# A change to a kernel

A Trainium2 kernel in Tile. Each change is traced through the code before it is run; then its result is given, and at the end why.

## The inputs

From the reference program:

~~~python
kernel_name = 'mk_cond_seq_d4_seqx_r4_e9a80c'
~~~

The reference program's inputs, by name, type and shape:

~~~text
x: float32 [4, 512, 288]
cond_1152: float32 [4, 288]
L0_cond_w_adaln: float32 [288, 1728]
L0_cond_b_adaln: float32 [1728]
L0_cond_w_qkv: float32 [288, 864]
L0_cond_b_qkv: float32 [864]
L0_cond_w_proj: float32 [288, 288]
L0_cond_b_proj: float32 [288]
L0_cond_w_gate: float32 [288, 4]
L0_cond_w1: float32 [4, 288, 1152]
L0_cond_b1: float32 [4, 1152]
L0_cond_w2: float32 [4, 1152, 288]
L0_cond_b2: float32 [4, 288]
L1_cond_W_qkv: float32 [288, 864]
L1_cond_b_qkv: float32 [864]
L1_cond_W_proj: float32 [288, 288]
L1_cond_b_proj: float32 [288]
L1_cond_W_fc1: float32 [288, 1152]
L1_cond_b_fc1: float32 [1152]
L1_cond_W_fc2: float32 [1152, 288]
L1_cond_b_fc2: float32 [288]
L1_cond_W_ada: float32 [288, 1728]
L1_cond_b_ada: float32 [1728]
L2_cond_P: float32 [288, 64]
L2_cond_W: float32 [2016, 288]
L2_cond_b: float32 [2016]
L3_cond_ln1_w: float32 [288]
L3_cond_ln1_b: float32 [288]
L3_cond_wq: float32 [288, 288]
L3_cond_wk: float32 [288, 288]
L3_cond_wv: float32 [288, 288]
L3_cond_wo: float32 [288, 288]
L3_cond_wo_b: float32 [288]
L3_cond_ln2_w: float32 [288]
L3_cond_ln2_b: float32 [288]
L3_cond_fc1_w: float32 [288, 1152]
L3_cond_fc1_b: float32 [1152]
L3_cond_fc2_w: float32 [1152, 288]
L3_cond_fc2_b: float32 [288]
L3_cond_ada_w: float32 [288, 1728]
L3_cond_ada_b: float32 [1728]
~~~

## The kernel

This version passes the check below. Parts that the changes do not touch are left out, as marked.

~~~python
from contextlib import ExitStack
import concourse.bass as bass
import concourse.tile as tile
from concourse import mybir
from concourse.masks import make_identity
from concourse._compat import with_exitstack
F32 = mybir.dt.float32
AF = mybir.ActivationFunctionType
ALU = mybir.AluOpType
AX = mybir.AxisListType
PSUM = bass.MemoryType.PSUM
B, T, C = 4, 512, 288
P = 128
NT = T // P
KC, CP = 3, 96
MC, RR = 2, 32
CR = (MC + 1) * P
# ... lines 18 to 20 left out
NF = FF // P
FW = 3
E = 4
RK = 64
NSQ = 16
NTAYLOR = 8
WR = 256
TINY = 1e-37
@with_exitstack
def kernel_body(ctx: ExitStack, tc: tile.TileContext, a: dict, out: bass.AP):
# ... lines 31 to 41 stand in the diff
        return bank("de", name)
    last = [None]
    def mm(*args, **kwargs):
        ins = nc.tensor.matmul(*args, **kwargs).ins
        if last[0] is not None:
            tc.add_manual_dep(
                ins,
                last[0].name,
                mybir.DependencyInfo(mybir.DependencyClass.NoSync, mybir.DependencyReason.DATA),
                reason="order",
            )
        last[0] = ins
    ident = cst.tile([P, P], F32, tag="ident", name="ident")
    make_identity(nc, ident)
    mhalf = cst.tile([P, NT], F32, tag="mhalf", name="mhalf")
    nc.gpsimd.memset(mhalf, -0.5)
    phalf = cst.tile([RK, 1], F32, tag="phalf", name="phalf")
    nc.gpsimd.memset(phalf, 0.5)
    sel = cst.tile([P, GH, DP], F32, tag="sel", name="sel")
    for i in range(GH):
# ... lines 62 to 70 stand in the diff
        nc.vector.memset(earlier[:, e, 0:e], 1.0)
    maxima = []
    for n in range(2):
        m = cst.tile([P, NT, NG * DP], F32, tag=f"max{n}", name=f"max{n}")
        nc.gpsimd.memset(m, 0.0)
# ... lines 76 to 88 stand in the diff
            n = min(P - f % P, CP - f % CP)
            nc.sync.dma_start(
                dst[f % P : f % P + n, f // P], src[f % CP : f % CP + n, f // CP]
            )
            f += n
    def remainder(dst, src, rows):
        for r in rows:
            nc.sync.dma_start(dst[r * RR : (r + 1) * RR], src[CP - RR : CP, KC - 1])
    def features(dst, src):
        full_chunks(dst, src)
        remainder(dst[:, MC], src, range(P // RR))
    def rows_of(t, c, r, cols):
        rows = slice(0, P) if c < MC else slice(r * RR, (r + 1) * RR)
        return t[rows, c, cols]
    def attention_weights(l):
        w = {}
        w["qk"] = wt.tile([P, MC, 2 * NG * P], F32, tag="wqk", name=f"wqk{l}")
        w["qkr"] = wt.tile([2 * RR, NG * P], F32, tag="wqkr", name=f"wqkr{l}")
        w["v"] = wt.tile([P, MC + 1, C], F32, tag="wv", name=f"wv{l}")
        w["p"] = wt.tile([P, NG, C], F32, tag="wp", name=f"wp{l}")
        w["bqk"] = wt.tile([P, 2 * NG], F32, tag="bqk", name=f"bqk{l}")
# ... lines 110 to 113 left out
        features(w["v"], a[f"wv{l}"])
        if f"bv{l}" in a:
            w["bv"] = wt.tile([P, C], F32, tag="bv", name=f"bv{l}")
            nc.sync.dma_start(w["bv"], a[f"bv{l}"].partition_broadcast(P))
        nc.sync.dma_start(w["p"], a[f"wp{l}"])
        return w
    def mlp_weights(l, e, pool=wt):
        w1 = []
        w2 = pool.tile([P, NF, C], F32, tag="w2", name=f"w2_{l}_{e}", bufs=1)
        b1 = wt.tile([P, NF], F32, tag="b1", name=f"b1_{l}_{e}", bufs=2)
        nc.sync.dma_start(b1, a[f"b1_{l}"][e])
        for n in range(NF // FW):
            t = wt.tile([P, MC + 1, FW * P], F32, tag="w1", name=f"w1_{l}_{e}_{n}", bufs=4)
            features(t, a[f"w1_{l}"][e, n])
            w1.append(t)
        nc.sync.dma_start(w2, a[f"w2_{l}"][e])
        return w1, b1, w2
    def repeated(copy, dst, src):
        copy(
            dst[:, MC * P : CR].rearrange("p (r f) -> p r f", f=RR),
            src[:, MC * P : C].unsqueeze(1).to_broadcast([dst.shape[0], P // RR, RR]),
# ... lines 135 to 197 stand in the diff
            for t in range(NT):
                mm(
                    ps[0:n, t * P : (t + 1) * P],
                    lhsT=src[:, t, kc * n : (kc + 1) * n],
                    rhs=ident,
                    is_transpose=True,
# ... lines 204 to 206 left out
            evacuate(dst[:, kc, :], ps[0:n, :], kc)
            yield T // 2
    def standardized(pool, l, i, b, eps):
        name = f"ln{l}_{i}_{b}"
        st = small.tile([P, NT, 6], F32, tag="st", name=f"{name}st")
        mv = small.tile([P, NT, 2], F32, tag="mv", name=f"{name}mv")
        ve = small.tile([P, NT], F32, tag="ve", name=f"{name}ve")
        rstd = small.tile([P, NT], F32, tag="rstd", name=f"{name}rstd")
# ... lines 215 to 217 left out
        nc.vector.tensor_scalar_add(ve, mv[:, :, 1], eps)
        nc.gpsimd.tensor_tensor(rstd, ve, mhalf, ALU.pow)
        xn = pool.tile([P, NT, CR], F32, tag="xn", name=f"{name}xn", bufs=1)
        for t in range(NT):
            def one(o, i):
                nc.vector.tensor_scalar(
                    o, i, mv[:, t, 0:1], rstd[:, t : t + 1], ALU.subtract, ALU.mult
                )
            one(xn[:, t, 0 : MC * P], x[:, b * NT + t, 0 : MC * P])
            repeated(one, xn[:, t, :], x[:, b * NT + t, :])
        return xn
    def laid(xn, hT, l, i, b, mod):
        def evacuate(o, ps, kc):
            nc.scalar.activation(
# ... lines 232 to 234 left out
                bias=mod[:, 2 * i, kc, b : b + 1],
                scale=mod[:, 2 * i + 1, kc, b : b + 1],
            )
        yield from transposed(xn, hT, f"ln{l}_{i}_{b}t", evacuate)
    def normed(pool, l, i, b, mod, eps, bufs=2):
        hT = pool.tile([P, MC + 1, T], F32, tag="hT", name=f"ln{l}_{i}_{b}hT", bufs=bufs)
# ... lines 241 to 253 stand in the diff
    uT = cst.tile([RK, C], F32, tag="uT", name="uT")
    heads = cst.tile([RK, RK], F32, tag="heads", name="heads")
    coefs = cst.tile([RK, RK], F32, tag="coefs", name="coefs")
# ... lines 257 to 272 stand in the diff
        w = small.tile([RK, 1], F32, tag="w", name=f"w_{k}")
        nc.vector.tensor_tensor_reduce(
            out=junk[:, 0 : C - k],
            in0=m[:, k:C],
            in1=v[:, 0 : C - k],
            scale=1.0,
            scalar=0.0,
            op0=ALU.mult,
            op1=ALU.add,
# ... lines 282 to 284 left out
    def apply(k, m, v, w):
        nc.vector.scalar_tensor_tensor(
            m[:, k:C], v[:, 0 : C - k], w, m[:, k:C], ALU.mult, ALU.add
        )
    def subspace():
# ... lines 290 to 292 left out
            in_=below,
            compare_op=ALU.is_gt,
            fill=0.0,
            base=0,
            pattern=[[-1, RK]],
            channel_multiplier=1,
# ... lines 299 to 310 stand in the diff
                junk[:, 0 : C - k - 1], v[:, 1 : C - k], AF.Square, accum_out=rest
            )
            nc.vector.scalar_tensor_tensor(n2, v[:, 0:1], v[:, 0:1], rest, ALU.mult, ALU.add)
            nc.gpsimd.tensor_tensor(nrm, n2, phalf, ALU.pow)
            nc.vector.tensor_scalar(sgn, v[:, 0:1], 0.0, 2.0, ALU.is_ge, ALU.mult)
            yield
            sn, den, rden = one("sn"), one("den"), one("rden")
            c, hd = coefs[:, k : k + 1], heads[:, k : k + 1]
            nc.vector.scalar_tensor_tensor(sn, sgn, -1.0, nrm, ALU.add, ALU.mult)
# ... lines 320 to 322 left out
            nc.vector.reciprocal(rden, den)
            nc.vector.scalar_tensor_tensor(c, rest, 0.0, rden, ALU.is_gt, ALU.mult)
            nc.vector.tensor_copy(v[:, 0:1], hd)
            w = dots(k, pT, v)
            w2 = one("w2")
            nc.vector.scalar_tensor_tensor(
# ... lines 329 to 338 stand in the diff
            nc.vector.scalar_tensor_tensor(
                w2, w, -1.0, coefs[:, k : k + 1], ALU.mult, ALU.mult
            )
            apply(k, uT, v, w2)
            yield
    dram = ctx.enter_context(tc.tile_pool(name="dram", bufs=1, space=bass.MemoryType.DRAM))
    def exponential():
        flat = dram.tile([B, RK * RK], F32, tag="flat", name="flat")
        for n in range(RK * RK // WR):
            cols = slice(n * WR, (n + 1) * WR)
            piece = stream.tile([CP, KC, C], F32, tag="st", name=f"wr_{n}")
# ... lines 350 to 360 stand in the diff
                )
            vs = bgp.tile([B, WR], F32, tag="rv", name=f"rv_{n}")
            nc.vector.tensor_add(vs, ps[0:B, 0:WR], bias)
            nc.sync.dma_start(flat[:, cols], vs)
            yield
# ... lines 366 to 372 stand in the diff
            nc.tensor.transpose(ps[:, b, :], up[:, b, :], ident[0:RK, 0:RK])
        s = bgp.tile([RK, B, RK], F32, tag="s", name="skew", bufs=1)
        ns = bgp.tile([RK, B, RK], F32, tag="ns", name="nskew", bufs=1)
        nc.vector.tensor_sub(s, up, ps[:, 0:B, :])
        nc.vector.tensor_scalar_mul(ns, s, -(2.0**-NSQ))
        nc.vector.tensor_scalar_mul(s, s, 2.0**-NSQ)
        yield
        m = s
        for k in range(NTAYLOR, 1, -1):
# ... lines 382 to 386 left out
            m2 = bgp.tile([RK, B, RK], F32, tag="m", name=f"m_{k}")
            nc.vector.scalar_tensor_tensor(m2, ps[:, 0:B, :], 1.0 / k, s, ALU.mult, ALU.add)
            m = m2
            yield
        ps = psb("psm")
        for b in range(B):
            nc.tensor.transpose(ps[:, b, :], m[:, b, :], ident[0:RK, 0:RK])
        nc.vector.tensor_copy(ef[:, 0:B, :], m)
        nc.vector.tensor_copy(ef[:, B : 2 * B, :], ps[:, 0:B, :])
        yield
        for k in range(NSQ):
# ... lines 398 to 404 left out
                    stop=True,
                )
            nc.vector.scalar_tensor_tensor(ef, ef, 2.0, ps, ALU.mult, ALU.add)
            yield
    def rotation():
# ... lines 410 to 416 stand in the diff
                    lhsT=uT[:, kc * CP : (kc + 1) * CP],
                    rhs=ef[:, b, :],
                    start=True,
                    stop=True,
                )
            nc.vector.tensor_copy(
                ue[:, b, :, :],
# ... lines 424 to 431 stand in the diff
            pool = es.enter_context(tc.tile_pool(name=name, bufs=2))
            hTs, xns, vs, qks, avs, raws, oTs, gbs = {}, {}, {}, {}, {}, {}, {}, {}
            def activations(b):
                hTs[b] = pool.tile([P, MC + 1, T], F32, tag="hT", name=f"{name}hT{b}")
                yield from laid(xns.pop(b), hTs[b], l, 0, b, mod)
            def values(b, t0):
# ... lines 438 to 441 left out
                ps = [bank("de", f"{name}psv{b}_{t0 + n}") for n in range(2)]
                def product(n, c):
                    q = slice((t0 + n) * P, (t0 + n + 1) * P)
                    mm(
                        ps[n][:, 0:C],
                        lhsT=rows_of(hTs[b], c, n, q),
                        rhs=rows_of(w["v"], c, n, slice(0, C)),
                        start=(c == MC),
                        stop=(c == MC - 1),
                    )
                for n in range(2):
                    product(n, MC)
                yield C
                for n in range(2):
                    for c in range(MC):
                        product(n, c)
                        yield C
# ... lines 459 to 465 left out
            def queries_and_keys(r):
                b, g = groups[r]
                ps = [bank("de", f"{name}psqk{r}_{s}") for s in range(2)]
                for s in range(2):
                    rows = slice(s * RR, (s + 1) * RR)
                    mm(
                        ps[s],
                        lhsT=w["qkr"][rows, g * P : (g + 1) * P],
                        rhs=hTs[b][rows, MC, :],
                        start=True,
                        stop=False,
                    )
                yield T
                for s in range(2):
                    j = s * NG + g
                    for c in range(MC):
                        mm(
                            ps[s],
                            lhsT=w["qk"][:, c, j * P : (j + 1) * P],
                            rhs=hTs[b][:, c, :],
                            start=False,
                            stop=(c == MC - 1),
                        )
                        yield T
                    t = pool.tile([P, T], F32, tag=f"qk{s}", name=f"{name}qk{r}_{s}", bufs=3)
                    nc.scalar.activation(t, ps[s], AF.Identity, bias=w["bqk"][:, j : j + 1])
                    qks[r, s] = t
            def heads_rows(i):
                return slice(i * DP, (i + 1) * DP)
            def row_max(r, t, i):
                m = maxima[r % 2].rearrange("p t (h d) -> p t h d", d=DP)
                ps = bank("sc", f"{name}m{r}_{t}_{i}")
                mm(
# ... lines 499 to 505 left out
            def weight(r, t, i):
                ps = bank("sc", f"{name}s{r}_{t}_{i}")
                mm(
                    ps,
                    lhsT=qks[r, 1][heads_rows(i), t * P : (t + 1) * P],
                    rhs=qks[r, 0][heads_rows(i), :],
# ... lines 512 to 518 stand in the diff
                for n in (2 * half, 2 * half + 1):
                    if new is not None:
                        row_max(new, t, n)
                    if old is not None:
                        i = (n + 2) % GH
                        ps[i] = weight(old, t, i)
            def sums(r, t, ps):
                b, g = groups[r]
                if t == 0:
                    avs[r] = bank("av", f"{name}av{r}")
                for i in (2, 3, 0, 1):
                    mm(
# ... lines 531 to 536 left out
                if t == NT - 1:
                    raws[r] = pool.tile([P, T], F32, tag="raw", name=f"{name}raw{r}")
                    nc.scalar.copy(raws[r], avs.pop(r))
            def shift(r):
                ps = misc(f"{name}sh{r}")
                m = maxima[r % 2]
                for t in range(NT):
                    mm(
                        ps[:, t * P : (t + 1) * P],
                        lhsT=m[:, t, :],
                        rhs=ident,
                        is_transpose=True,
# ... lines 549 to 553 left out
            def normalize(r):
                b, g = groups[r]
                raw = raws.pop(r)
                ps = misc(f"{name}den{r}")
                mm(ps, lhsT=sel.rearrange("p h d -> p (h d)"), rhs=raw, start=True, stop=True)
                yield T
                oT = pool.tile([P, T], F32, tag="oT", name=f"{name}oT{r}", bufs=6)
                rec = pool.tile([P, T], F32, tag="rec", name=f"{name}rec{r}")
                for t in range(NT):
                    q = slice(t * P, (t + 1) * P)
# ... lines 564 to 566 left out
            def project(b, t):
                if t == 0:
                    gbs[b] = gate_of(pool, l, 0, b, gate)
                ps = bank("de", f"{name}pp{b}_{t}")
                for g in range(NG):
                    mm(
# ... lines 573 to 575 left out
                        start=(g == 0),
                        stop=(g == NG - 1),
                    )
                    yield C
                add_gated(pool, ps[:, 0:C], gbs[b], b * NT + t, f"{name}r{b}_{t}")
# ... lines 581 to 590 stand in the diff
                if g == 1 and b + 1 < B:
                    jobs.append((KC * T // 2, activations(b + 1)))
                if g >= 2 and b + 1 < B:
                    jobs.append(((2 * MC + 1) * C, values(b + 1, 2 * (g - 2))))
                for gap, t in ((3, 0), (3, 1), (4, 2), (4, 3)):
                    if r >= NG + gap - 1 and (r - gap) % NG == NG - 1 and (r - gap) // NG < B:
                        jobs.append((NG * C, project((r - gap) // NG, t)))
                return jobs
            def run(jobs, done, until):
                while jobs and done + T // 3 < until:
                    got = next(jobs[0][1], None)
                    if got is None:
                        jobs.pop(0)
# ... lines 604 to 606 left out
            xns[0] = standardized(pool, l, 0, 0, eps)
            first = [activations(0), queries_and_keys(0), values(0, 0), values(0, 2)]
            for job in first:
                for _ in job:
                    pass
            for r in range(len(groups) + 4):
                new = r if r < len(groups) else None
                old = r - 1 if 0 <= r - 1 < len(groups) else None
                jobs = others(r)
                before = [0, 0, T, 0, T, 0, T, 0] if old is not None else [0] * (2 * NT)
                part = (sum(n for n, _ in jobs) + sum(before)) / (2 * NT)
                done, until, late = 0, 0, None
                for t in range(NT):
                    ps = {}
                    for half in range(2):
                        quad(new, old, t, half, ps)
                        until += part - before[2 * t + half]
                        if half == 0 and late is not None:
# ... lines 625 to 632 stand in the diff
                if late is not None:
                    sums(old, NT - 1, late)
    def add_gated(pool, y, g, tt, name):
# ... lines 636 to 643 stand in the diff
                ps = bank("de", f"{name}o{i}_{t}")
                for f in range(NF):
                    mm(
                        ps[:, 0:C],
                        lhsT=hm[:, f, t * P : (t + 1) * P],
                        rhs=w2[:, f, :],
# ... lines 650 to 655 stand in the diff
            while jobs and n > 0:
                if next(jobs[0][1], end) is end:
                    jobs.pop(0)
                else:
                    jobs[0][2] -= 1
                    n -= 1
        end = object()
        chunks = [(i, f) for i in range(items) for f in range(NF)]
        for k in range(0, len(chunks), 4):
            ps = []
            for r, (i, f) in enumerate(chunks[k : k + 4]):
                if f == 0:
                    while jobs and jobs[0][0] <= i - 2:
                        run(1)
                    its[i] = ready(i)
                    hms[i] = pool.tile([P, NF, T], F32, tag="hm", name=f"{name}hm{i}")
                ps.append(bank("sc", f"{name}h{i}_{f}"))
            for r, (i, f) in enumerate(chunks[k : k + 4]):
                hT, w1 = its[i][0:2]
                mm(
                    ps[r],
                    lhsT=rows_of(w1[f // FW], MC, r, slice(f % FW * P, (f % FW + 1) * P)),
                    rhs=rows_of(hT, MC, r, slice(0, T)),
# ... lines 679 to 681 left out
            for r, (i, f) in enumerate(chunks[k : k + 4]):
                hT, w1, b1, _, func = its[i]
                for c in range(MC):
                    mm(
                        ps[r],
                        lhsT=w1[f // FW][:, c, f % FW * P : (f % FW + 1) * P],
                        rhs=hT[:, c, :],
# ... lines 689 to 694 stand in the diff
            if prepare is not None:
                prepare(k // 4)
            if jobs:
                left = max(1, NF * (jobs[0][0] + 2) // 4 - k // 4)
                run(-(-jobs[0][2] // left))
        run(len(chunks) * NT)
    def mlp(l, weights, mod, gate, eps, func, store):
        w1, b1, w2 = weights
        name = f"f{l}"
        with ExitStack() as es:
            pool = es.enter_context(tc.tile_pool(name=name, bufs=2))
            b2 = wt.tile([P, C], F32, tag="b2", name=f"{name}b2")
            nc.sync.dma_start(b2, a[f"b2_{l}"].partition_broadcast(P))
            hTs, gbs, xns = {0: normed(pool, l, 1, 0, mod, eps)}, {}, {}
            def ready(b):
                gbs[b] = gate_of(pool, l, 1, b, gate)
                return hTs.pop(b), w1, b1, w2, func
            def prepare(k):
# ... lines 713 to 715 left out
                if n not in xns and n not in hTs:
                    xns[n] = standardized(pool, l, 1, n, eps)
                elif n in xns and xns[n] is not None:
                    hTs[n] = pool.tile([P, MC + 1, T], F32, tag="hT", name=f"{name}hT{n}")
                    for _ in laid(xns[n], hTs[n], l, 1, n, mod):
                        pass
                    xns[n] = None
            def contract(b, t, ps):
                tt = b * NT + t
                y = pool.tile([P, C], F32, tag="y", name=f"{name}y{b}_{t}", bufs=3)
                nc.vector.tensor_add(y, ps, b2)
                add_gated(pool, y, gbs[b], tt, f"{name}r{b}_{t}")
                if store:
                    nc.sync.dma_start(out[b, t * P : (t + 1) * P, :], x[:, tt, :])
            feed_forward(pool, name, B, ready, contract, prepare)
    def experts(l, weights, mod, gate, eps):
        name = f"e{l}"
# ... lines 733 to 802 stand in the diff
        def four(n):
            return small.tile(shape, F32, tag=n, name=f"{name}{n}", bufs=2)
        ahead, tie = four("ahead"), four("tie")
        other = lg.unsqueeze(2).to_broadcast(shape)
        own = lg.unsqueeze(3).to_broadcast(shape)
        nc.vector.tensor_tensor(ahead, other, own, ALU.is_gt)
        nc.vector.tensor_tensor(tie, other, own, ALU.is_equal)
        nc.vector.tensor_mul(tie, tie, earlier.unsqueeze(1).to_broadcast(shape))
        nc.vector.tensor_add(ahead, ahead, tie)
        rank = small.tile([P, NT, E], F32, tag="rank", name=f"{name}rank", bufs=2)
        nc.vector.tensor_reduce(rank, ahead, AX.X, ALU.add)
        top = small.tile([P, NT], F32, tag="top", name=f"{name}top", bufs=2)
        nc.vector.tensor_reduce(top, lg, AX.X, ALU.max)
        p = small.tile([P, NT, E], F32, tag="pe", name=f"{name}pe", bufs=2)
        nc.vector.tensor_sub(p, lg, top.unsqueeze(2).to_broadcast([P, NT, E]))
        nc.scalar.activation(p, p, AF.Exp)
        nc.vector.scalar_tensor_tensor(p, rank, 2.0, p, ALU.is_lt, ALU.mult)
        s = small.tile([P, NT], F32, tag="se", name=f"{name}se", bufs=2)
        nc.vector.tensor_reduce(s, p, AX.X, ALU.add)
        nc.vector.reciprocal(s, s)
        nc.vector.tensor_mul(cw, p, s.unsqueeze(2).to_broadcast([P, NT, E]))
    def rotate():
        with ExitStack() as es:
            pool = es.enter_context(tc.tile_pool(name="rot", bufs=2))
            for b in range(B):
                xT = pool.tile([CP, KC, T], F32, tag="xT", name=f"xT{b}")
                for _ in transposed(
# ... lines 830 to 832 left out
                    lambda o, ps, kc: nc.scalar.copy(o, ps),
                    CP,
                ):
                    pass
                ps = misc(f"rw{b}")
                for kc in range(KC):
                    nc.tensor.matmul(
                        ps[0:RK, :],
                        lhsT=ue[:, b, kc, :],
                        rhs=xT[:, kc, :],
                        start=(kc == 0),
                        stop=(kc == KC - 1),
                    )
                wT = pool.tile([RK, T], F32, tag="wT", name=f"wT{b}")
                nc.scalar.copy(wT, ps[0:RK, :])
                for t in range(NT):
                    ps = misc(f"rd{b}_{t}")
                    nc.tensor.matmul(
                        ps[:, 0:C], lhsT=wT[:, t * P : (t + 1) * P], rhs=uT, start=True, stop=True
                    )
# ... lines 853 to 879 stand in the diff
    return np.ascontiguousarray(w.reshape(KC, CP, -1).transpose(1, 0, 2))
def _heads(w):
    import numpy as np
    o = np.zeros((w.shape[0], H, DP), w.dtype)
    o[:, :, :D] = w.reshape(w.shape[0], H, D)
    return o.reshape(w.shape[0], H * DP)
def _layout(i):
    import numpy as np
    a = {"x": i["x"], "cT": _chunks(i["cond_1152"].T)}
    def attention(l, wq, wk, wv, bq, bk, wp, bp):
        a[f"wqk{l}"] = _chunks(np.concatenate([_heads(wq), _heads(wk)], 1))
        a[f"wv{l}"] = _chunks(wv)
        b = np.zeros((2, H, DP), np.float32)
        if bq is not None:
            b[0, :, :D] = bq.reshape(H, D)
            b[1, :, :D] = bk.reshape(H, D)
        b[1, :, D] = 1.0
        a[f"bqk{l}"] = np.ascontiguousarray(b.reshape(2 * NG, P).T)
        p = np.zeros((H, DP, C), wp.dtype)
        p[:, :D] = wp.reshape(H, D, C)
        p[0, D] = bp
        a[f"wp{l}"] = np.ascontiguousarray(p.reshape(NG, P, C).transpose(1, 0, 2))
    def ada(l, w, b):
        a[f"ada{l}"] = np.stack([_chunks(w[:, j * C : (j + 1) * C]) for j in range(6)])
        a[f"adab{l}"] = np.ascontiguousarray(b.reshape(6, KC, CP).transpose(2, 0, 1))
        a[f"adag{l}"] = np.ascontiguousarray(b.reshape(6, C)[2::3])
    def mlp(l, w1, b1, w2, b2):
        w1 = w1.reshape(-1, KC, CP, NF // FW, FW * P).transpose(0, 3, 2, 1, 4)
# ... lines 908 to 910 left out
        a[f"b2_{l}"] = b2
    for l, q in ((0, "L0_cond_"), (1, "L1_cond_")):
# ... lines 913 to 915 left out
        cut = [slice(n * C, (n + 1) * C) for n in range(3)]
        attention(
# ... lines 918 to 923 left out
    a["wgate"] = _chunks(i["L0_cond_w_gate"])
# ... lines 925 to 927 left out
    a["pT"] = np.ascontiguousarray(i["L2_cond_P"].T)
    iu, ju = np.triu_indices(RK, k=1)
    w = np.zeros((C, RK, RK), np.float32)
    w[:, iu, ju] = i["L2_cond_W"].T
    w = _chunks(w.reshape(C, RK * RK))
    a["wrot"] = np.ascontiguousarray(w.reshape(CP, KC, -1, WR).transpose(2, 0, 1, 3))
# ... lines 934 to 959 left out
~~~

## The check

Each version is built for the chip and then run in the instruction-level simulator with its race detector on. The run must end, and the outputs must be finite and agree with the reference within bounds. A version can fail by a data race, a semaphore race, a deadlock, NaN or inf, wrong values, a read of memory that it has not written, or a refusal by the build. The simulator fills memory that was never written with NaN and refuses most reads of bytes that still belong to an earlier tile. Tile gives a tile its slot at its first write; tiles of one tag take their slots in the order in which the code first writes them, while other ready work may be reordered; a deadlock over slots is found when the kernel is built. The race detector takes semaphore waits and drains, with what follows from them, as order. Queue order serves between TensorE's matmuls and transposes, except in the row-tile case below; on another engine it does not order a compute instruction's write after an earlier compute instruction's read, whatever the distance. It also counts as data races, when nothing orders them, two engines on one PSUM bank and 32-partition quadrant, reads included; two matmuls from different row tiles of one tiling mode into one bank and quadrant; and two Pool instructions in which different Q7 cores both read or both write the same 16 partitions, the cores being counted from each operand's start partition. A wait on an engine's compute instruction covers its earlier compute instructions. Most reads of SBUF or PSUM bytes last written under another tensor's name are refused, padding included.

## Change 1, to the kernel above

~~~diff
--- before.py
+++ after.py
@@ -31,11 +31,11 @@
     nc = tc.nc
     cst = ctx.enter_context(tc.tile_pool(name="cst", bufs=1))
     wt = ctx.enter_context(tc.tile_pool(name="wt", bufs=1))
-    stream = ctx.enter_context(tc.tile_pool(name="stream", bufs=2))
+    stream = ctx.enter_context(tc.tile_pool(name="stream", bufs=3))
     bgp = ctx.enter_context(tc.tile_pool(name="bgp", bufs=2))
     small = ctx.enter_context(tc.tile_pool(name="small", bufs=4))
     psum = ctx.enter_context(tc.tile_pool(name="psum", bufs=1, space=PSUM))
-    banks = {"sc": 4, "de": 2, "av": 1, "bg": 1}
+    banks = {"sc": 4, "de": 3, "av": 1}
     def bank(tag, name):
         return psum.tile([P, 512], F32, tag=tag, name=name, bufs=banks[tag])
     def misc(name):
@@ -62,9 +62,6 @@
         nc.vector.tensor_copy(
             sel[:, i, :], ident[:, i * DP + D : i * DP + D + 1].to_broadcast([P, DP])
         )
-    pick = cst.tile([B, B, P], F32, tag="pick", name="pick")
-    for b in range(B):
-        nc.vector.tensor_copy(pick[:, b, :], ident[0:B, b : b + 1].to_broadcast([B, P]))
     earlier = cst.tile([P, E, E], F32, tag="earlier", name="earlier")
     nc.vector.memset(earlier, 0.0)
     for e in range(1, E):
@@ -76,13 +73,13 @@
         maxima.append(m)
     cT = cst.tile([CP, KC, B], F32, tag="cT", name="cT")
     nc.sync.dma_start(cT, a["cT"])
-    siluT = cst.tile([CP, KC, B], F32, tag="siluT", name="siluT")
-    nc.scalar.activation(siluT, cT, AF.Silu)
+    siluT = cst.tile([CP, KC, RR], F32, tag="siluT", name="siluT")
+    nc.gpsimd.memset(siluT, 0.0)
+    nc.scalar.activation(siluT[:, :, 0:B], cT, AF.Silu)
     x = cst.tile([P, B * NT, C], F32, tag="x", name="x")
     def load_x(b):
-        nc.sync.dma_start(
-            x[:, b * NT : (b + 1) * NT, :], a["x"][b].rearrange("(t p) c -> p t c", p=P)
-        )
+        for t in range(NT):
+            nc.sync.dma_start(x[:, b * NT + t, :], a["x"][b, t * P : (t + 1) * P, :])
     def full_chunks(dst, src):
         f = 0
         while f < MC * P:
@@ -135,63 +132,71 @@
         )
     def modulation(l):
         bias = wt.tile([P, MC + 1, 6], F32, tag="adab", name=f"adab{l}", bufs=2)
-        features(bias, a[f"adab{l}"].rearrange("p j k -> p k j"))
         mod = wt.tile([P, 4, MC + 1, B], F32, tag="mod", name=f"mod{l}", bufs=2)
         gate = wt.tile([B, 2, C], F32, tag="gate", name=f"gate{l}", bufs=2)
-        nc.sync.dma_start(gate, a[f"adag{l}"].partition_broadcast(B))
-        for i in range(2):
-            rows = small.tile([B, 2, CR], F32, tag="rows", name=f"rows{l}_{i}", bufs=1)
+        def half(i):
+            pieces = []
             for n in range(3):
                 piece = stream.tile([CP, KC, C], F32, tag="st", name=f"ada{l}_{i}_{n}")
                 nc.sync.dma_start(piece, a[f"ada{l}"][3 * i + n])
-                ps = misc(f"psada{l}_{i}_{n}")
-                for kc in range(KC):
+                pieces.append(piece)
+            if i == 0:
+                features(bias, a[f"adab{l}"].rearrange("p j k -> p k j"))
+                nc.sync.dma_start(gate, a[f"adag{l}"].partition_broadcast(B))
+            yield
+            ps = misc(f"psada{l}_{i}")
+            for kc in range(KC):
+                for n in range(3):
+                    q = (n + 1) % 3
                     nc.tensor.matmul(
-                        ps[0:B, 0:C],
+                        ps[q * RR : (q + 1) * RR, 0:C],
                         lhsT=siluT[:, kc, :],
-                        rhs=piece[:, kc, :],
+                        rhs=pieces[n][:, kc, :],
                         start=(kc == 0),
                         stop=(kc == KC - 1),
                     )
-                if n == 2:
-                    nc.vector.tensor_add(gate[:, i, :], gate[:, i, :], ps[0:B, 0:C])
-                else:
-                    nc.vector.tensor_copy(rows[:, n, 0 : MC * P], ps[0:B, 0 : MC * P])
-                    repeated(nc.scalar.copy, rows[:, n, :], ps[0:B, :])
-                if n == 1:
-                    ps = misc(f"psmod{l}_{i}")
-                    for m in range(2 * (MC + 1)):
-                        nc.tensor.transpose(
-                            ps[:, m * B : (m + 1) * B],
-                            rows[:, m // (MC + 1), m % (MC + 1) * P : (m % (MC + 1) + 1) * P],
-                            ident[0:B, 0:B],
-                        )
-                    nc.vector.tensor_add(
-                        mod[:, 2 * i : 2 * i + 2, :, :],
-                        ps[:, 0 : 2 * (MC + 1) * B].rearrange(
-                            "p (n m b) -> p n m b", n=2, b=B
-                        ),
-                        bias[:, :, 3 * i : 3 * i + 2]
-                        .rearrange("p m n -> p n m")
-                        .unsqueeze(3)
-                        .to_broadcast([P, 2, MC + 1, B]),
-                    )
-                    nc.vector.tensor_scalar_add(
-                        mod[:, 2 * i + 1, :, :], mod[:, 2 * i + 1, :, :], 1.0
-                    )
-        if f"lnw{l}" in a:
-            shape = [P, MC + 1, B]
-            lnw = wt.tile([P, MC + 1, 2], F32, tag="lnw", name=f"lnw{l}")
-            lnb = wt.tile([P, MC + 1, 2], F32, tag="lnb", name=f"lnb{l}")
-            features(lnw, a[f"lnw{l}"].rearrange("p i k -> p k i"))
-            features(lnb, a[f"lnb{l}"].rearrange("p i k -> p k i"))
-            for i in range(2):
-                sh, sc = mod[:, 2 * i, :, :], mod[:, 2 * i + 1, :, :]
+            nc.vector.tensor_add(gate[:, i, :], gate[:, i, :], ps[0:B, 0:C])
+            rows = small.tile([P, CR], F32, tag="rows", name=f"rows{l}_{i}", bufs=1)
+            for q in (1, 2):
+                r = slice(q * RR, (q + 1) * RR)
+                nc.vector.tensor_copy(rows[r, 0 : MC * P], ps[r, 0 : MC * P])
+                repeated(nc.scalar.copy, rows[r, :], ps[r, :])
+            yield
+            ps = misc(f"psmod{l}_{i}")
+            for c in range(MC + 1):
+                for q in (1, 2):
+                    r = slice(q * RR, (q + 1) * RR)
+                    m = (q - 1) * (MC + 1) + c
+                    nc.tensor.transpose(
+                        ps[:, m * RR : (m + 1) * RR], rows[r, c * P : (c + 1) * P], ident[r, r]
+                    )
+            nc.vector.tensor_add(
+                mod[:, 2 * i : 2 * i + 2, :, :],
+                ps[:, 0 : 2 * (MC + 1) * RR].rearrange("p (n m b) -> p n m b", n=2, b=RR)[
+                    :, :, :, 0:B
+                ],
+                bias[:, :, 3 * i : 3 * i + 2]
+                .rearrange("p m n -> p n m")
+                .unsqueeze(3)
+                .to_broadcast([P, 2, MC + 1, B]),
+            )
+            sh, sc = mod[:, 2 * i, :, :], mod[:, 2 * i + 1, :, :]
+            nc.vector.tensor_scalar_add(sc, sc, 1.0)
+            if f"lnw{l}" in a:
+                shape = [P, MC + 1, B]
+                lnw = wt.tile([P, MC + 1, 2], F32, tag="lnw", name=f"lnw{l}_{i}")
+                lnb = wt.tile([P, MC + 1, 2], F32, tag="lnb", name=f"lnb{l}_{i}")
+                features(lnw, a[f"lnw{l}"].rearrange("p i k -> p k i"))
+                features(lnb, a[f"lnb{l}"].rearrange("p i k -> p k i"))
                 t = small.tile(shape, F32, tag="lnt", name=f"lnt{l}_{i}", bufs=2)
                 nc.vector.tensor_mul(t, sc, lnb[:, :, i : i + 1].to_broadcast(shape))
                 nc.vector.tensor_add(sh, sh, t)
                 nc.vector.tensor_mul(sc, sc, lnw[:, :, i : i + 1].to_broadcast(shape))
-        return mod, gate
+            yield
+        def work():
+            for i in range(2):
+                yield from half(i)
+        return mod, gate, work()
     def transposed(src, dst, name, evacuate, n=P):
         for kc in range(KC):
             ps = misc(f"{name}_{kc}")
@@ -241,13 +246,11 @@
         for _ in laid(standardized(pool, l, i, b, eps), hT, l, i, b, mod):
             pass
         return hT
+    def spread(row, n):
+        return row.unsqueeze(1).to_broadcast([1, n, row.shape[1]])
     def gate_of(pool, l, i, b, gate):
-        ps = misc(f"psg{l}_{i}_{b}")
-        nc.tensor.matmul(
-            ps[:, 0:C], lhsT=pick[:, b, :], rhs=gate[:, i, :], start=True, stop=True
-        )
         g = pool.tile([P, C], F32, tag="g", name=f"g{l}_{i}_{b}")
-        nc.scalar.copy(g, ps[:, 0:C])
+        nc.sync.dma_start(g, spread(gate[b : b + 1, i, :], P))
         return g
     pT = cst.tile([RK, C], F32, tag="pT", name="pT")
     nc.sync.dma_start(pT, a["pT"])
@@ -257,16 +260,9 @@
     below = cst.tile([RK, RK], F32, tag="below", name="below")
     ue = cst.tile([CP, B, KC, RK], F32, tag="ue", name="ue")
     ef = cst.tile([RK, 2 * B, RK], F32, tag="ef", name="ef")
-    def reflector(k, ps):
-        nc.tensor.matmul(
-            ps[0:RK, 0 : C - k],
-            lhsT=ident[0:RK, k : k + 1].to_broadcast([RK, RK]),
-            rhs=pT[:, k:C],
-            start=True,
-            stop=True,
-        )
-        v = bgp.tile([RK, C], F32, tag="v", name=f"v_{k}")
-        nc.scalar.copy(v[:, 0 : C - k], ps[0:RK, 0 : C - k])
+    def reflector(n, k):
+        v = bgp.tile([RK, C], F32, tag="v", name=f"{n}_{k}", bufs=3)
+        nc.sync.dma_start(v[:, 0 : C - k], spread(pT[k : k + 1, k:C], RK))
         return v
     def dots(k, m, v):
         junk = bgp.tile([RK, C], F32, tag="junk", name=f"junk_{k}", bufs=1)
@@ -299,12 +295,11 @@
         )
         nc.gpsimd.memset(uT, 0.0)
         nc.gpsimd.tensor_copy(uT[:, 0:RK], ident[0:RK, 0:RK])
+        v = reflector("v", 0)
         yield
         for k in range(RK):
             def one(n):
                 return small.tile([RK, 1], F32, tag=n, name=f"{n}_{k}")
-            ps = bank("bg", f"qr_{k}")
-            v = reflector(k, ps)
             junk = bgp.tile([RK, C], F32, tag="junk2", name=f"sq_{k}", bufs=1)
             rest, n2, nrm, sgn = one("rest"), one("n2"), one("nrm"), one("sgn")
             nc.scalar.activation(
@@ -329,10 +324,15 @@
                 w2, w, c, below[:, k : k + 1], ALU.mult, ALU.mult
             )
             apply(k, pT, v, w2)
+            if k < RK - 1:
+                v = reflector("v", k + 1)
             yield
+        ahead = [reflector("u", RK - 1)]
+        yield
         for k in range(RK - 1, -1, -1):
-            ps = bank("bg", f"qb_{k}")
-            v = reflector(k, ps)
+            v = ahead.pop()
+            if k > 0:
+                ahead.append(reflector("u", k - 1))
             nc.vector.tensor_copy(v[:, 0:1], heads[:, k : k + 1])
             w = dots(k, uT, v)
             w2 = small.tile([RK, 1], F32, tag="w2", name=f"w2b_{k}")
@@ -350,11 +350,11 @@
             nc.sync.dma_start(piece[:, :, 0:WR], a["wrot"][n])
             bias = bgp.tile([B, WR], F32, tag="rbias", name=f"rb_{n}")
             nc.sync.dma_start(bias, a["brot"][:, cols].partition_broadcast(B))
-            ps = bank("bg", f"psr_{n}")
+            ps = bank("de", f"psr_{n}")
             for kc in range(KC):
                 nc.tensor.matmul(
                     ps[0:B, 0:WR],
-                    lhsT=siluT[:, kc, :],
+                    lhsT=siluT[:, kc, 0:B],
                     rhs=piece[:, kc, 0:WR],
                     start=(kc == 0),
                     stop=(kc == KC - 1),
@@ -366,7 +366,7 @@
         up = bgp.tile([RK, B, RK], F32, tag="up", name="up", bufs=1)
         nc.sync.dma_start(up, flat.rearrange("b (i j) -> i b j", j=RK))
         def psb(n):
-            ps = bank("bg", n)
+            ps = bank("de", n)
             return ps[0:RK, :].rearrange("p (m j) -> p m j", j=RK)
         ps = psb("psup")
         for b in range(B):
@@ -410,7 +410,7 @@
         yield from subspace()
         yield from exponential()
         for b in range(B):
-            ps = bank("bg", f"psue_{b}")
+            ps = bank("de", f"psue_{b}")
             for kc in range(KC):
                 nc.tensor.matmul(
                     ps[0:CP, kc * RK : (kc + 1) * RK],
@@ -424,8 +424,11 @@
                 ps[0:CP, 0 : KC * RK].rearrange("p (k j) -> p k j", j=RK),
             )
             yield
-    beside = rotation()
-    def attention(l, w, mod, gate, eps, steps):
+    beside = [rotation()]
+    def tick():
+        while beside and next(beside[0], beside) is beside:
+            beside.pop(0)
+    def attention(l, w, mod, gate, eps):
         name = f"a{l}"
         groups = [(b, g) for b in range(B) for g in range(NG)]
         with ExitStack() as es:
@@ -512,7 +515,7 @@
                     start=True,
                     stop=True,
                 )
-                p = pool.tile([P, T], F32, tag="p", name=f"{name}p{r}_{t}_{i}", bufs=9)
+                p = pool.tile([P, T], F32, tag="p", name=f"{name}p{r}_{t}_{i}", bufs=8)
                 nc.scalar.activation(p, ps, AF.Exp, scale=D**-0.5)
                 return p
             def quad(new, old, t, half, ps):
@@ -581,10 +584,10 @@
             def others(r):
                 jobs = []
                 n = len(groups)
+                if r + 1 < n:
+                    jobs.append(((2 * MC + 1) * T, queries_and_keys(r + 1)))
                 if 0 <= r - 2 < n:
                     jobs.append((T, normalize(r - 2)))
-                if r + 1 < n:
-                    jobs.append(((2 * MC + 1) * T, queries_and_keys(r + 1)))
                 b, g = r // NG, r % NG
                 if g == 0 and b + 1 < B:
                     xns[b + 1] = standardized(pool, l, 0, b + 1, eps)
@@ -625,8 +628,7 @@
                             sums(old, t - 1, late)
                         done = run(jobs, done, until)
                     late = ps if old is not None else None
-                    for _ in range(steps):
-                        next(beside, None)
+                    tick()
                 run(jobs, done, float("inf"))
                 if new is not None:
                     shift(new)
@@ -636,8 +638,13 @@
         t = pool.tile([P, C], F32, tag="gated", name=name, bufs=3)
         nc.vector.tensor_mul(t, y, g)
         nc.gpsimd.tensor_add(x[:, tt, :], x[:, tt, :], t)
-    def feed_forward(pool, name, items, ready, contract, prepare=None):
-        hms, its, jobs = {}, {}, []
+    def feed_forward(pool, name, items, ready, contract, prepare=None, pace=3000):
+        hms, its, jobs, streamed = {}, {}, [], [0]
+        def went(columns):
+            streamed[0] += columns
+            if streamed[0] >= pace:
+                streamed[0] -= pace
+                tick()
         def contraction(i):
             hm, w2 = hms.pop(i), its.pop(i)[3]
             for t in range(NT):
@@ -650,6 +657,7 @@
                         start=(f == 0),
                         stop=(f == NF - 1),
                     )
+                    went(C)
                     yield
                 contract(i, t, ps[:, 0:C])
         def run(n):
@@ -689,6 +697,7 @@
                         start=False,
                         stop=(c == MC - 1),
                     )
+                    went(T)
                 nc.scalar.activation(hms[i][:, f, :], ps[r], func, bias=b1[:, f : f + 1])
                 if f == NF - 1:
                     jobs.append([i, contraction(i), NT * NF])
@@ -733,70 +742,57 @@
         with ExitStack() as es:
             pool = es.enter_context(tc.tile_pool(name=name, bufs=2))
             one = es.enter_context(tc.tile_pool(name=f"{name}one", bufs=1))
-            wg = wt.tile([P, MC + 1, E], F32, tag="wg", name="wg")
-            features(wg, a["wgate"])
-            b2 = wt.tile([E, C], F32, tag="b2e", name="b2e")
-            nc.sync.dma_start(b2, a[f"b2_{l}"])
+            wg = wt.tile([P, MC + 1, RR], F32, tag="wg", name="wg")
+            nc.gpsimd.memset(wg, 0.0)
+            features(wg[:, :, 0:E], a["wgate"])
             cw = one.tile([P, B * NT, E], F32, tag="cw", name="cw")
             hTs, gbs = [], []
             for b in range(B):
                 hT = normed(pool, l, 1, b, mod, eps, bufs=B)
                 hTs.append(hT)
-                ps = misc(f"{name}lg{b}")
-                for t in range(NT):
-                    for c in range(MC + 1):
-                        nc.tensor.matmul(
-                            ps[:, t * E : (t + 1) * E],
-                            lhsT=rows_of(hT, c, 0, slice(t * P, (t + 1) * P)),
-                            rhs=rows_of(wg, c, 0, slice(0, E)),
+                ps = misc(f"{name}lT{b}")
+                for c in range(MC + 1):
+                    for t in range(NT):
+                        mm(
+                            ps[t * RR : (t + 1) * RR, 0:P],
+                            lhsT=rows_of(wg, c, 0, slice(0, RR)),
+                            rhs=rows_of(hT, c, 0, slice(t * P, (t + 1) * P)),
                             start=(c == 0),
                             stop=(c == MC),
                         )
+                lT = small.tile([P, P], F32, tag="lT", name=f"{name}lT{b}", bufs=2)
+                nc.vector.tensor_copy(lT, ps[:, 0:P])
+                ps = misc(f"{name}lg{b}")
+                mm(ps[:, 0:P], lhsT=lT, rhs=ident, is_transpose=True, start=True, stop=True)
                 lg = small.tile([P, NT, E], F32, tag="lg", name=f"{name}l{b}", bufs=2)
-                nc.vector.tensor_copy(lg, ps[:, 0 : NT * E].rearrange("p (t e) -> p t e", e=E))
+                nc.vector.tensor_copy(
+                    lg, ps[:, 0:P].rearrange("p (t e) -> p t e", e=RR)[:, :, 0:E]
+                )
                 choose(f"{name}{b}", lg, cw[:, b * NT : (b + 1) * NT, :])
                 g = one.tile([P, C], F32, tag=f"g{b}", name=f"{name}g{b}")
-                ps = misc(f"{name}psg{b}")
-                nc.tensor.matmul(
-                    ps[:, 0:C], lhsT=pick[:, b, :], rhs=gate[:, 1, :], start=True, stop=True
-                )
-                nc.scalar.copy(g, ps[:, 0:C])
+                nc.sync.dma_start(g, spread(gate[b : b + 1, 1, :], P))
                 gbs.append(g)
-            def add(y, b, t, e):
-                tt = b * NT + t
-                s = pool.tile([P, C], F32, tag="gated", name=f"{name}r{b}_{t}_{e}", bufs=3)
-                if e is None:
-                    nc.vector.tensor_mul(s, y, gbs[b])
-                else:
-                    nc.vector.scalar_tensor_tensor(
-                        s, y, cw[:, tt, e : e + 1], gbs[b], ALU.mult, ALU.mult
-                    )
-                nc.gpsimd.tensor_add(x[:, tt, :], x[:, tt, :], s)
-            for b in range(B):
-                ps = misc(f"{name}ct{b}")
-                for t in range(NT):
-                    nc.tensor.transpose(
-                        ps[0:E, t * P : (t + 1) * P], cw[:, b * NT + t, :], ident
-                    )
-                cwT = small.tile([E, T], F32, tag="cwT", name=f"{name}cwT{b}", bufs=1)
-                nc.vector.tensor_copy(cwT, ps[0:E, :])
-                for t in range(NT):
-                    ps = misc(f"{name}cb{b}_{t}")
-                    nc.tensor.matmul(
-                        ps[:, 0:C], lhsT=cwT[:, t * P : (t + 1) * P], rhs=b2, start=True, stop=True
-                    )
-                    add(ps[:, 0:C], b, t, None)
-            loaded = {0: weights}
+            loaded, b2s = {0: weights}, {}
             def ready(i):
                 e, b = i // B, i % B
-                if b == 0 and e > 0:
-                    loaded[e] = mlp_weights(l, e, one if e % 2 else wt)
+                if b == 0:
+                    if e > 0:
+                        loaded[e] = mlp_weights(l, e, one if e % 2 else wt)
+                    b2 = pool.tile([P, C], F32, tag="b2", name=f"{name}b2_{e}")
+                    nc.sync.dma_start(b2, a[f"b2_{l}"][e : e + 1, :].partition_broadcast(P))
+                    b2s[e] = b2
                 w1, b1, w2 = loaded[e]
                 return hTs[b], w1, b1, w2, AF.Gelu_apprx_tanh
             def contract(i, t, ps):
-                for _ in range(3):
-                    next(beside, None)
-                add(ps, i % B, t, i // B)
+                e, b = i // B, i % B
+                tt = b * NT + t
+                y = pool.tile([P, C], F32, tag="y", name=f"{name}y{i}_{t}", bufs=3)
+                nc.vector.tensor_add(y, ps, b2s[e])
+                s = pool.tile([P, C], F32, tag="gated", name=f"{name}r{i}_{t}", bufs=3)
+                nc.vector.scalar_tensor_tensor(
+                    s, y, cw[:, tt, e : e + 1], gbs[b], ALU.mult, ALU.mult
+                )
+                nc.gpsimd.tensor_add(x[:, tt, :], x[:, tt, :], s)
             feed_forward(pool, name, E * B, ready, contract)
     def choose(name, lg, cw):
         shape = [P, NT, E, E]
@@ -853,27 +849,34 @@
                     tt = b * NT + t
                     nc.vector.tensor_add(x[:, tt, :], x[:, tt, :], ps[:, 0:C])
     load_x(0)
-    mod, gate = modulation(0)
+    mod, gate, work = modulation(0)
+    next(work)
     w = attention_weights(0)
-    for b in range(1, B):
-        load_x(b)
+    for _ in range(2):
+        next(work)
+    beside.insert(0, work)
+    load_x(1)
+    load_x(2)
+    load_x(3)
     weights = mlp_weights(0, 0)
-    attention(0, w, mod, gate, 1e-6, 1)
-    nxt = modulation(1)
+    attention(0, w, mod, gate, 1e-6)
     w = attention_weights(1)
+    *nxt, work = modulation(1)
+    beside.insert(0, work)
     experts(0, weights, mod, gate, 1e-6)
     mod, gate = nxt
     weights = mlp_weights(1, 0)
-    attention(1, w, mod, gate, 1e-6, 1)
-    for _ in beside:
-        pass
-    nxt = modulation(3)
+    *nxt, work = modulation(3)
+    beside.append(work)
+    attention(1, w, mod, gate, 1e-6)
+    while beside:
+        tick()
     w = attention_weights(3)
     mlp(1, weights, mod, gate, 1e-6, AF.Gelu_apprx_tanh, False)
     mod, gate = nxt
     weights = mlp_weights(3, 0)
     rotate()
-    attention(3, w, mod, gate, 1e-5, 0)
+    attention(3, w, mod, gate, 1e-5)
     mlp(3, weights, mod, gate, 1e-5, AF.Gelu, True)
 def _chunks(w):
     import numpy as np
~~~

### Trace

1. Hunks in order.
- Pools: `stream` bufs 2→3; PSUM tags become sc 4, de 3, av 1; `bg` is dropped.
- `pick` is removed.
- `siluT` widens to [96,3,32], with a Pool memset and Silu into columns 0:4; `load_x` becomes four DMAs.
- `modulation` becomes a generator: three `st` pieces, column-tiled matmuls into one `de` bank, `rows` [128,384], six transposes from partitions 32:64 and 64:96 into one `de` bank, per-half `lnw`/`lnb`.
- `gate_of` and `reflector` become SBUF→SBUF broadcast DMAs through `spread`; tag `v` gets bufs=3 and is prefetched.
- `exponential`, `psb` and `rotation` move from `bg` to `de`.
- `tick()` drives a list `beside`; `p` bufs 9→8; the job order in `others` is swapped.
- `feed_forward` ticks through `went`.
- `experts`: `wg` is padded to 32 columns, logits are column-tiled into `lT` and transposed, and b2 is added per expert.
- The main sequence interleaves the modulation halves.

2. PSUM total: 4+3+1 = 8 banks, the same count as 4+2+1+1. It fits.

3. `siluT`. `nc.gpsimd.memset(siluT, 0.0)` covers all [96,3,32] and starts at partition 0. The activation then overwrites columns 0:4 of the same tile, a write-after-write that Tile tracks. `lhsT=siluT[:, kc, :]` reads only written bytes; output rows 4..31 of each quadrant are zero.

4. Modulation matmuls, i=0. kc=0: n=0→q=1, `ps[32:64, 0:288]`, start; n=1→q=2, `ps[64:96]`, start; n=2→q=0, `ps[0:32]`, start. kc=1 and kc=2 repeat with start false, stop at kc=2. Do three open groups in one bank clear each other's bits? The Trainium skill, "PSUM — Partial Sum Buffer", states that a `first_mm` clears only the quadrants it writes, so groups in different quadrants are independent. All three operands start at SBUF partition 0 with K=96: one row tile, three column tiles. The gate (n=2) lands in `ps[0:B]`, where `tensor_add(gate[:, i, :], ...)` reads it. Shift sits in q=1 and scale in q=2.

5. `st` slots. Three pieces are live until kc=2, and bufs=3 holds them. Between the first `yield` and the matmuls, `attention_weights(0)` uses only `wt`. For later halves `work` is either at the front of `beside` or follows a finished `rotation`, so no `wr_n` piece is written between the two ticks. No slot cycle forms here.

6. Evacuation. For q=1,2, VectorE copies `ps[r, 0:256]` and ScalarE reads `ps[r, 256:288]` broadcast 4× into `rows[r, 256:384]`. Two engines touch one bank and quadrant, but through the same PSUM tile, where Tile serialises different engines. `rows[0:32]` and `rows[96:128]` are never written and never read.

7. The transposes into `psmod`. One tile: `ps = misc(f"psmod{l}_{i}")`, [128,512] fp32, one bank. The loop:
- c=0, q=1: in `rows[32:64, 0:128]`, `ident[32:64, 32:64]`, m=0, out `ps[:, 0:32]`.
- c=0, q=2: in `rows[64:96, 0:128]`, `ident[64:96, 64:96]`, m=3, out `ps[:, 96:128]`.
- c=1, q=1: m=1, out `ps[:, 32:64]`; q=2: m=4, out `ps[:, 128:160]`.
- c=2, q=1: m=2, out `ps[:, 64:96]`; q=2: m=5, out `ps[:, 160:192]`.
Columns are disjoint, and the index m matches the later `(n m b)` rearrange with n=2, b=32.

8. Which array tile does each use? A transpose is a matmul. The Trainium skill, "TensorE: Matmul & The Clock Gate", states that the row tile comes from the operands' SBUF start partition and that matmuls in distinct row groups run concurrently, a few ns apart. Here K=32 and M=128 for all six: one tiling mode, row tile alternating 32, 64, 32, 64. Every output spans partitions 0:128, so all four quadrants of the same bank are written each time.

9. What orders c=0,q=1 against c=0,q=2? They are adjacent on TensorE. The second needs `rows[64:96, 0:128]`, written by VectorE after reading `psada`; that wait covers that copy and the earlier matmuls, not the first transpose. No other engine reads `psmod` between the two. They are plain `nc.tensor.transpose` calls, and even the `mm` edge is `NoSync`, an order without a semaphore. Tile gives these two TensorE instructions queue order only, which the check does not accept across row tiles of one tiling mode in one bank and quadrant. The Trainium skill's PSUM page states that different row tiles may not write one bank at the same time, disjoint columns or not, and that software must synchronise them. The old code read `rows` at partitions 0:4 with `ident[0:B, 0:B]`, a single row tile. Passing row-tiled loops such as `values`, `queries_and_keys` and `feed_forward` each give every row tile its own `bank(...)`. The new loop puts two row tiles into one bank with nothing between them: a PSUM bank conflict, whatever order the scheduler gives the six.

10. When is it met? `next(work)` runs to the first yield, and `for _ in range(2): next(work)` runs the matmuls and then these transposes for l=0, i=0. `attention(0, ...)` needs the resulting `mod` in `laid`, so this is at the start of the run.

11. `spread`. `gate[b:b+1, i, :]` is [1,288]; the pattern is [1,128,288] with partition in dim 0 and a step of 0 in dim 1. The source repeats, the destination names each element once, and no later dim steps partitions. Whether the builder accepts a [1,128,288] source against a [128,288] destination, the Trainium skill does not say. `gate[:, 1, :]` is completed by half 1 within three ticks of `attention(0)`, long before `experts` reads it.

12. Reflector prefetch. `reflector("v", k+1)` is traced after `apply(k, pT, ...)`, so it reads the updated row; k=62 fetches `pT[63:64, 63:288]`. In the backward loop `pT` is no longer written. At most two `v` tiles are live against bufs=3.

13. `de` with ticks. `went` can tick inside `contraction` with one `de` tile open; a tick step takes one more and finishes with it before yielding, so 2 of 3. In attention `queries_and_keys` or `values` holds two, the tick takes the third and releases it by its own copy.

14. `p` bufs=8. `late` holds four tiles from t−1; half 0 adds two, `sums(old, t - 1, late)` frees four, half 1 adds two. Peak six in trace order, under eight.

15. Expert logits. c=0,1 use K=128; c=2 uses `rows_of(..., MC, 0, ...)`, partitions 0:32 for every t, so one row tile. Outputs `ps[t*32:(t+1)*32, 0:128]` take one quadrant each. `lT` is fully written, its transpose gives [token, (t,e32)], and `[:, :, 0:E]` selects the logits. Summing cw·(y+b2_e)·g over e equals the old split form. `b2` has two slots: expert e+2's load follows the `while jobs and jobs[0][0] <= i - 2` drain of expert e.

16. `mod`/`gate`, bufs=2: layer 3's tiles take layer 0's slots, whose last readers lie in `experts`, traced earlier. `lnw`/`lnb` per half have bufs=1 and their reads finish within the half. The SBUF total cannot be formed from the printed lines: `stream` grows by 3456 B, `p` shrinks by 2048 B, `pick` frees 2048 B.

17. Weighing. The row-tile conflict of steps 7 to 9 follows from the printed lines on every schedule and comes in the first modulation half. A build refusal over the `spread` DMA shape or SBUF space would come earlier but is only possible. The forecast is a data race on the `psmod` bank between transposes from row tiles 32 and 64.

Verdict before the run: it fails with a data race (chance of passing: 10 in 100).

### Result

The version failed with a data race.

~~~text
PsumBankConflict: PSUM bank conflict (core 0): PE WRITE(psmod0_0_173) and the earlier PE WRITE(psmod0_0_173) both use PSUM bank 2, partitions 0-31, and nothing orders them: the earlier instruction is PE instruction #10 and engine PE is only synchronized with PE instructions through #9. PSUM collision: two Tensor Engine matmuls from different row tiles (stationary operands at SBUF partitions 32 and 64, tiling mode 32x128) write the same PSUM bank quadrant (partitions 0-127 and 0-127) without ordering. The PE array runs different row tiles of one tiling mode concurrently; on trn2 this is NRT error 1004 (PSUM_COLLISION) at 4 or more fp32 columns per matmul and silently wrong sums at 1-2 columns.
Prior Instruction I-174 :  PE Matmult wait:S[DVE_49]>=27 out=[dt.float32@psmod0_0_173_set:[[512, 128], [1, 32]]] in=[dt.float32@ident_73_set+4128:[[128, 32], [1, 32]], dt.float32@rows0_0_168_set+12288:[[384, 32], [1, 128]]] start_tensor_calc=True stop_tensor_calc=True is_transpose=True tile_size=(32, 128) tile_position=(32, 0) 
Current Instruction I-175 :  PE Matmult wait:S[DVE_49]>=28 out=[dt.float32@psmod0_0_173_set+96:[[512, 128], [1, 32]]] in=[dt.float32@ident_73_set+8256:[[128, 32], [1, 32]], dt.float32@rows0_0_168_set+24576:[[384, 32], [1, 128]]] start_tensor_calc=True stop_tensor_calc=True is_transpose=True tile_size=(32, 128) tile_position=(64, 0) 
~~~

## Trying a fix

Step 9 found it: I-174 and I-175 are the transposes of `rows[32:64]` and `rows[64:96]`, tile positions (32, 0) and (64, 0), both writing `psmod0_0_173` with PE synchronized only through #9. One transpose per chunk over partitions 0:96 leaves one row tile and one bank.

~~~diff
--- before.py
+++ after.py
@@ -158,21 +158,19 @@
             nc.vector.tensor_add(gate[:, i, :], gate[:, i, :], ps[0:B, 0:C])
             rows = small.tile([P, CR], F32, tag="rows", name=f"rows{l}_{i}", bufs=1)
-            for q in (1, 2):
-                r = slice(q * RR, (q + 1) * RR)
-                nc.vector.tensor_copy(rows[r, 0 : MC * P], ps[r, 0 : MC * P])
-                repeated(nc.scalar.copy, rows[r, :], ps[r, :])
+            r = slice(0, 3 * RR)
+            nc.vector.tensor_copy(rows[r, 0 : MC * P], ps[r, 0 : MC * P])
+            repeated(nc.scalar.copy, rows[r, :], ps[r, :])
             yield
             ps = misc(f"psmod{l}_{i}")
             for c in range(MC + 1):
-                for q in (1, 2):
-                    r = slice(q * RR, (q + 1) * RR)
-                    m = (q - 1) * (MC + 1) + c
-                    nc.tensor.transpose(
-                        ps[:, m * RR : (m + 1) * RR], rows[r, c * P : (c + 1) * P], ident[r, r]
-                    )
+                nc.tensor.transpose(
+                    ps[:, c * 3 * RR : (c + 1) * 3 * RR],
+                    rows[r, c * P : (c + 1) * P],
+                    ident[r, r],
+                )
             nc.vector.tensor_add(
                 mod[:, 2 * i : 2 * i + 2, :, :],
-                ps[:, 0 : 2 * (MC + 1) * RR].rearrange("p (n m b) -> p n m b", n=2, b=RR)[
-                    :, :, :, 0:B
+                ps[:, 0 : 3 * (MC + 1) * RR].rearrange("p (m n b) -> p n m b", n=3, b=RR)[
+                    :, 1:3, :, 0:B
                 ],
                 bias[:, :, 3 * i : 3 * i + 2]
~~~

All three transposes start at partition 0 with K=96, so no second row tile writes `psmod`. They fill columns 0:288 of 512, and the view takes n=1 and n=2, shift and scale. `rows[0:96]` is fully written, since the padded `siluT` fills all 32 rows of each quadrant. The count of `de` tiles is unchanged, and the failing version was already built. The main risk is a later race or wrong value that the first stop hid. Chance of passing: 80 in 100.

The patched version passed the check.

The run confirms that transposes from one row tile clear the conflict and that the view `[:, 1:3, :, 0:B]` gives right values; the patched version was not run on a chip. It cures the fault by removing the second row tile and adds no wait. It gives up the separate transposes per quadrant: the gate rows are now copied and transposed too, though nothing reads them there. No other printed place shows the slip.

## Why change 1 failed

The rule stands in the message and in the Trainium skill, "PSUM — Partial Sum Buffer": different row tiles of one tiling mode may not write one bank and quadrant at once, disjoint columns or not. Before the change, the transposes read `rows` with `ident[0:B, 0:B]` from partition 0, a single row tile, so queue order sufficed.

A chip would be harmed: the skill page, agreeing with the message, gives a collision error at 4 or more fp32 columns, and these write 32 (not run on hardware).

The trace in hindsight. Steps 7 to 9 decided it and named the reported pair before the run. Step 16's SBUF total could not be formed from printed lines, and steps 13 and 14 rested partly on left-out ones. The build settled the doubts over the `spread` DMA and SBUF space, and the patched version keeps those lines, the slot counts and the column-tiled matmuls unchanged. Step 6's unwritten `rows[0:32]` is filled in the patched version, because its transposes read it.

To carry over. When a change feeds matmuls or transposes from different SBUF start partitions, as here 32 and 64 with K=32, list the row tile, tiling mode, bank and output quadrants of each instruction. Two row tiles of one tiling mode that write the same bank and quadrant, even in disjoint columns, need separate banks or quadrants, or a semaphore wait or an explicit drain between them, or operands that all start in a single row tile; queue order alone does not serve.
